# A change to a kernel

A Trainium2 kernel in Tile for eight cores. Each change is traced through the code before it is run; then its result is given, and at the end why.

## The inputs

From the reference program:

~~~python
kernel_name = 'mk_sandwich_d2_jaxref_r8_bdbc2e'
~~~

The reference program's inputs, by name, type and shape, before any split over the cores:

~~~text
L0_attn_hidden_states: bfloat16 [16, 256, 128]
L0_attn_Wq: bfloat16 [128, 128]
L0_attn_bq: bfloat16 [128]
L0_attn_Wk: bfloat16 [128, 128]
L0_attn_bk: bfloat16 [128]
L0_attn_Wv: bfloat16 [128, 128]
L0_attn_bv: bfloat16 [128]
L0_attn_Wo: bfloat16 [128, 128]
L0_attn_bo: bfloat16 [128]
L0_attn_ln_w: bfloat16 [128]
L0_attn_ln_b: bfloat16 [128]
L0_ffn_shared_w1: bfloat16 [512, 128]
L0_ffn_shared_w2: bfloat16 [128, 512]
L0_ffn_experts_w1: bfloat16 [8, 512, 128]
L0_ffn_experts_w2: bfloat16 [8, 128, 512]
L0_ffn_gate_w: bfloat16 [8, 128]
L1_attn_w_v: bfloat16 [128, 128]
L1_attn_b_v: bfloat16 [128]
L1_attn_w_wqk: bfloat16 [128, 256]
L1_attn_b_wqk: bfloat16 [256]
L1_attn_w_qk: bfloat16 [128, 256]
L1_attn_b_qk: bfloat16 [256]
L1_attn_w_out: bfloat16 [128, 128]
L1_attn_b_out: bfloat16 [128]
L1_attn_w_pos_embedding: bfloat16 [127]
L1_attn_pos_embedding: bfloat16 [511]
L1_ffn_Wr: bfloat16 [128, 16]
L1_ffn_Wg: bfloat16 [16, 128, 64]
L1_ffn_Wu: bfloat16 [16, 128, 64]
L1_ffn_Wd: bfloat16 [16, 64, 128]
L1_ffn_Sg: bfloat16 [128, 128]
L1_ffn_Su: bfloat16 [128, 128]
L1_ffn_Sd: bfloat16 [128, 128]
~~~

## The kernel

This version passes the check below. Parts that the changes do not touch are left out, as marked.

~~~python
from itertools import zip_longest
import numpy as np
import concourse.bass as bass
import concourse.tile as tile
from concourse import mybir
F32 = mybir.dt.float32
BF = mybir.dt.bfloat16
ACT = mybir.ActivationFunctionType
OP = mybir.AluOpType
AX = mybir.AxisListType
PSUM = bass.MemoryType.PSUM
EPS = 1e-5
NB = 2
S = 256
D = 128
NH = 16
HD = 8
def input_shard_spec():
    eight = ("core_a", "core_b", "hbm")
    return {
        "L0_attn_hidden_states": (eight, None, None),
        "L0_ffn_experts_w1": (eight, None, None),
        "L0_ffn_experts_w2": (eight, None, None),
    }
# ... lines 25 to 37 left out
class Net:
    def __init__(self, tc, ins, outs):
        self.tc, self.nc, self.outs = tc, tc.nc, outs
        self.starting, self.sides, self.rest, self.stT, self.loT = [], [], [None] * NB, [None] * NB, [None] * NB
        self.xT, self.G, self.CT, self.qk1 = [None] * NB, [None] * NB, [None] * NB, [None] * NB
        self.good, self.defer, self.gated, self.ahead, self.late, self.weighed, self.shift, self.qkw = None, 0, 0, 40, 0, 0, [None] * NB, [None] * NB
        self.ins = {k: v[tuple(slice(None) for _ in v.shape)] for k, v in ins.items()}
    def load(self, cp):
        nc, ins = self.nc, self.ins
        t = lambda shape, dt, name: cp.tile(shape, dt, name=name)
        sync, act, gp = nc.sync, nc.scalar, nc.gpsimd
# ... lines 49 to 137 left out
        self.rz = t([128, NB, 4, 32], F32, "rz")
        self.x1 = [t([128, 2, D], F32, f"xres{b}") for b in range(NB)]
    def prep_small(self):
        nc = self.nc
        ps = self.pp.tile([128, 128], BF, name="prep_ps", tag="ps1")
        nc.tensor.transpose(ps[:], self.gw[:], self.ident)
        nc.vector.tensor_copy(self.gwt[:], ps[:, 0:8])
        pf = self.pp.tile([128, 4], F32, name="flip_ps", tag="ps1")
        nc.tensor.matmul(pf[:, 0:3], self.flip, self.bq4r[:, 4:7], start=True, stop=True)
        nc.vector.tensor_copy(self.bq4[:], self.bq4r[:, 0:4])
        nc.vector.tensor_copy(self.posb[:, 0:1], pf[:, 1:2])
        nc.vector.tensor_copy(self.posb[:, 1:2], pf[:, 0:1])
        nc.vector.tensor_copy(self.posb[:, 2:3], pf[:, 2:3])
    def prep_w(self, e, a0, a1):
        ps = self.pp.tile([128, a1 - a0, 128], BF, name="prepw_ps", tag="ps1")
        for a in range(a0, a1):
            c = a % 4
            src = self.w2n[:, e].rearrange("p (q c) -> p c q", c=4)[:, c] if a >= 4 else self.w1n[:, e, c]
            self.nc.tensor.transpose(ps[:, a - a0], src, self.ident)
        return ps[:].rearrange("p a q -> p (a q)")
    def prepare(self):
        yield 4.0
        for half in range(2):
            ps = self.prep_w(1, 4 * half, 4 * half + 4)
            self.nc.vector.tensor_copy(self.wt[1][:, half].rearrange("p c q -> p (c q)"), ps)
            yield 1.4
        self.prep_small()
    def spread(self):
        with self.tc.collective(replica_groups=[list(range(8))], shared_outs=[self.wall[:]], sems=1) as cc:
            (recv,) = cc.sems
            flat = lambda a: a.rearrange("p a c q -> p (a c q)")
            cc.remote_dma_broadcast_einops(self.wall[:].rearrange("p r a c q -> p r (a c q)"), flat(self.wt[0][:]), remote_sem=recv, repeat="R p f -> S p R f")
            cc.wait_inc(recv, 16, acquire=[self.wall[:]])
    def weights(self, e, half):
        return self.wt[1][:, half] if e == 8 else self.wall[:, e, half]
    def stats(self, y, n, tag):
        nc, wp = self.nc, self.wp
        st = wp.tile([128, n, 6], F32, name="bnst", tag=tag + "st")
        mv = wp.tile([128, n, 2], F32, name="bnmv", tag=tag + "mv")
        for i in range(n):
            nc.vector.bn_stats(st[:, i], y[i])
        for i in range(n):
            nc.vector.bn_aggr(mv[:, i], st[:, i])
        return mv
    def urgent(self, b):
        if b is None:
            return self.tc.high_priority(offset=1)
        return self.tc.high_priority(offset=800 if b and self.ahead > 40 else -self.defer)
    def rstd(self, b, mv, tag):
        nc, wp = self.nc, self.wp
        rs = wp.tile([128, 2], F32, name="rs", tag=tag + "rs")
        ve = wp.tile([128, 2], F32, name="ve", tag=tag + "ve")
        (nc.vector if b or self.ahead <= 40 else nc.gpsimd).tensor_scalar(ve[:], mv[:, :, 1], EPS, None, OP.add)
        nc.gpsimd.tensor_tensor(rs[:], ve[:], self.nhalf, OP.pow)
        return rs
    def add_ln(self, b, y, x_in):
        nc, wp = self.nc, self.wp
        with self.urgent(b if self.ahead > 40 else None):
            mv = self.stats(y, 2, "a")
            rs = self.rstd(b, mv, "a")
        yield 1.9
        for i in range(2):
            with self.urgent(b):
                nc.vector.scalar_tensor_tensor(self.x1[b][:, i], y[i], rs[:, i:i + 1], x_in[:, i], OP.mult, OP.add)
        if self.shift[b] is None:
            self.shift[b] = wp.tile([128, 2], F32, name=f"shift{b}", bufs=1)
            nc.gpsimd.tensor_tensor(self.shift[b][:], mv[:, :, 0], rs[:], OP.mult)
        else:
            sh = wp.tile([128, 2], F32, name="sh", tag="sh")
            nc.gpsimd.tensor_tensor(sh[:], mv[:, :, 0], rs[:], OP.mult)
            nc.gpsimd.tensor_tensor(self.shift[b][:], self.shift[b][:], sh[:], OP.add)
    def ln(self, b):
        nc, wp = self.nc, self.wp
        with self.urgent(b if self.ahead > 40 else None):
            mv = self.stats([self.x1[b][:, i] for i in range(2)], 2, "b")
            return mv, self.rstd(b, mv, "b")
    def spin(self, n, out):
        for _ in range(n):
            self.nc.tensor.matmul(out, self.wt[1][:, 0, 0], self.wt[1][:, 0, 0:2].rearrange("p c q -> p (c q)")[:, 0:out.shape[-1]], start=True, stop=True)
    def attend(self, b, qT, kz, v1, bias=None, before=None, lag=3):
# ... lines 218 to 221 left out
        def weigh(n):
            for kt, gp, jp, ex in todo[:n]:
                for gg in range(2):
                    for jj in range(2):
                        h = 4 * (2 * gp + gg) + 2 * jp + jj
                        for qt in range(2):
                            nc.tensor.matmul(av[:, qt, h], ex[:, gg, jj, qt * 128:(qt + 1) * 128], v1[:, kt, h],
                                             start=state["first"], stop=True, skip_group_check=True)
                            state["first"] = False
            del todo[:n]
        for c in range(8):
            kt, gp, jp = c // 4, c % 2, (c // 2) % 2
            sim = self.bp.tile([128, 2, 2, S], F32, name="sim", tag="big")
# ... lines 235 to 239 left out
            ex = self.wp.tile([128, 2, 2, S], BF, name="ex", tag="ex", bufs=6)
            nc.scalar.activation(ex[:], sim[:], ACT.Exp, bias=0.0 if bias is None else bias[:, kt:kt + 1])
            todo.append((kt, gp, jp, ex))
            for do in (before or {}).get(c, ()):
                do()
            if c % 2 and c >= lag:
                if av is None:
                    av = self.pp.tile([128, 2, NH, HD + 1], F32, name="av", tag=f"ps{b}")
                weigh(2 if c < 7 else len(todo) - 2)
            yield 0.904
        self.rest[b] = lambda: (weigh(len(todo)), av)[1]
    def tick(self, dt):
        for side in self.sides:
            side[0] -= dt
        while self.sides:
            side = min(self.sides, key=lambda s: s[0])
            if side[0] > 0:
                break
            self.advance(side)
    def advance(self, side):
        with self.tc.high_priority(offset=self.ahead if side[2] is None else side[2]):
            dt = next(side[1], None)
        if dt is None:
            self.sides.remove(side)
        else:
            side[0] += dt
    def launch(self, gen, ahead=None):
        self.starting.append([0, gen, ahead])
    def run(self, main):
        for dt in main:
            self.tick(dt)
        for side in self.starting:
            self.sides.append(side)
            self.advance(side)
        self.starting = []
    def until(self, ready):
        while not ready():
            self.tick(max(0, min(s[0] for s in self.sides)))
    def normalise(self, av, rz, out):
        nc = self.nc
        nc.vector.reciprocal(rz, av[:, :, :, HD])
        nc.vector.tensor_tensor(out, av[:, :, :, 0:HD], rz.unsqueeze(3).broadcast_to([128, 2, NH, HD]), OP.mult)
    def transpose2(self, b, src, dst):
        nc = self.nc
        ps = self.pp.tile([128, 2, 128], BF, name="tp", tag=f"ps{b}")
        for i in range(2):
            nc.tensor.transpose(ps[:, i], src[:, i], self.ident)
        with self.urgent(self.ahead > 40 or None):
            nc.vector.tensor_copy(dst, ps[:].rearrange("p i q -> p (i q)"))
    def start(self):
        nc, wp = self.nc, self.wp
        T = 4
        x = self.x_bf[:].rearrange("p b i d -> p (b i) d")
        both = lambda name, shape, dt=F32: [wp.tile(shape, dt, name=f"{name}{b}", bufs=1) for b in range(NB)]
        mv = wp.tile([128, T, 2], F32, name="mv0", bufs=1)
        dummy = self.dummy = wp.tile([128, 2], F32, name="dummy", bufs=1)
        st, sd, rs = both("st0", [128, 2, 6]), both("sdn", [128, 2]), both("rsn", [128, 2])
        xi, xT = both("xi", [128, 2, D], BF), both("xT0", [128, S], BF)
        ss, nrm, rn = both("ss0", [128, 2, 32]), both("nrm0", [128, 2, 32]), both("rn0", [128, 2, 32])
        qk = both("qk0", [128, 2, 2 * D], BF)
# ... lines 300 to 302 left out
        for b in range(NB):
            for i in range(2):
                nc.vector.bn_stats(st[b][:, i], x[:, 2 * b + i])
            for i in range(2):
                nc.vector.bn_aggr(mv[:, 2 * b + i], st[b][:, i])
            nc.scalar.activation(sd[b][:], mv[:, 2 * b:2 * b + 2, 1], ACT.Sqrt, bias=self.epsc[:, 1:2], scale=1.0 + EPS)
        def scaled(b, i):
            nc.vector.tensor_scalar(xi[b][:, i], x[:, 2 * b + i], mv[:, 2 * b + i, 0:1], rs[b][:, i:i + 1], OP.subtract, OP.mult)
        def flipped(b):
            ps = self.pp.tile([128, 2, 128], BF, name="xps", tag=f"ps{b}")
            for i in range(2):
                nc.tensor.transpose(ps[:, i], xi[b][:, i], self.ident)
            return ps
        def affine(b, ps):
            nc.vector.tensor_scalar(xT[b][:], ps[:].rearrange("p i q -> p (i q)"), self.lnwbf[:, 0:1], self.lnwbf[:, 1:2], OP.mult, OP.add)
        def bias(b):
            for i in range(2):
                nc.tensor.matmul(qkv[b][:, i, 0:3 * D], self.row0[0:1], self.bqkv[:], start=True, stop=False)
        def project(b, i):
            nc.tensor.matmul(qkv[b][:, i, 0:3 * D], xT[b][:, i * 128:(i + 1) * 128], self.wqkv[:].rearrange("p a d -> p (a d)"), start=False, stop=True)
        qkv = [self.bp.tile([128, 2, 512], F32, name="qkvps", tag="big") for _ in range(NB)]
        nc.vector.reciprocal(rs[0][:], sd[0][:])
        for i in range(2):
            scaled(0, i)
        xps = flipped(0)
        bias(0)
        nc.vector.tensor_copy(self.lnwbf[:], self.lnwb[:])
        nc.vector.reciprocal(rs[1][:], sd[1][:])
        scaled(1, 0)
        affine(0, xps)
# ... lines 333 to 336 left out
        affine(1, xps)
        bias(1)
        for i in range(2):
            project(1, i)
        def squares(b, i):
            sq = wp.tile([128, 2 * D], F32, name="sq0", bufs=3)
            nc.scalar.activation(sq[:], qkv[b][:, i, 0:2 * D], ACT.Square)
            return sq
        def sums(b, i, sq):
            nc.vector.reduce_sum(ss[b][:, i], sq[:].rearrange("p (h d) -> p h d", d=HD), axis=AX.X)
        def values(b):
            for i in range(2):
                nc.scalar.copy(self.v1[0][b][:, i, :, 0:HD], qkv[b][:, i, 2 * D:3 * D].rearrange("p (h d) -> p h d", d=HD))
        def norms(b):
            nc.scalar.activation(nrm[b][:], ss[b][:], ACT.Sqrt)
        def divided(b, i):
            nc.vector.reciprocal(rn[b][:, i], nrm[b][:, i])
            nc.vector.scalar_tensor_tensor(qk[b][:, i].rearrange("p (h d) -> p h d", d=HD), rn[b][:, i].unsqueeze(2).broadcast_to([128, 32, HD]), 1e12,
                                           qkv[b][:, i, 0:2 * D].rearrange("p (h d) -> p h d", d=HD), OP.min, OP.mult)
        def turned(b):
            tps = self.pp.tile([128, 2, 2, 128], BF, name="qkT", tag=f"ps{b}")
# ... lines 358 to 360 left out
            qT = wp.tile([128, S], BF, name=f"qT0_{b}", bufs=1)
            kz = wp.tile([128, 4, S], BF, name=f"kz0_{b}", bufs=1)
            nc.vector.tensor_copy(qT[:], tps[:, 0].rearrange("p i q -> p (i q)"))
            kT = tps[:, 1].rearrange("p i q -> p (i q)").unsqueeze(1)
            for j in (0, 2):
                nc.vector.tensor_tensor(kz[:, j:j + 2], kT.broadcast_to([128, 2, S]), self.selm[:, j:j + 2], OP.mult)
            self.qT0[b], self.kz0[b] = qT, kz
            self.q0[b] = qT
        sd0 = wp.tile([128, T], F32, name="sd0", bufs=1)
# ... lines 370 to 375 left out
        values(0)
        nc.scalar.activation(sd0[:], mv[:, :, 1], ACT.Sqrt, bias=self.epsc[:, 0:1])
        values(1)
        sums(1, 0, sq[1][0])
# ... lines 380 to 390 left out
        def second():
            yield 2.5
            turned(1)
            gp = nc.gpsimd
            nm = wp.tile([128, T], F32, name="nm0", bufs=1)
            rs0 = wp.tile([128, T], F32, name="rs0", bufs=1)
            L = wp.tile([128, T, D], F32, name="L", bufs=1)
            self.Lh = wp.tile([128, T, D], BF, name="Lh", bufs=1)
            self.Ll = wp.tile([128, T, D], BF, name="Ll", bufs=1)
            nc.vector.reciprocal(rs0[:], sd0[:])
            gp.tensor_scalar(nm[:], mv[:, :, 0], -1.0, None, OP.mult)
            for i in range(T):
                gp.tensor_scalar(L[:, i], x[:, i], nm[:, i:i + 1], rs0[:, i:i + 1], OP.add, OP.mult)
                gp.tensor_tensor(L[:, i], L[:, i], self.bo[:], OP.add)
                gp.tensor_copy(self.Lh[:, i], L[:, i])
                gp.tensor_tensor(self.Ll[:, i], L[:, i], self.Lh[:, i], OP.subtract)
        self.sides.append([0, second(), None])
    def settle(self, b, stage, name, wait=1.8):
        wp = self.wp
# ... lines 410 to 412 left out
        st = wp.tile([128, 2, NH, HD], BF, name=f"state{name}", tag="state")
        with self.tc.high_priority(offset=800 if stage == 3 and b else 1):
            self.normalise(av, self.rz[:, b, stage].rearrange("p (q h) -> p q h", q=2), st[:])
        yield 0.9
        sT = wp.tile([128, S], BF, name=f"stateT{name}", tag="stateT")
        self.transpose2(b, st[:].rearrange("p q h d -> p q (h d)"), sT[:])
        self.stT[b] = sT
        yield 1.6 if stage == 3 and b == 0 else 0.7
    def l0_step(self, b, step):
        yield from self.attend(b, self.qT0[b], self.kz0[b], self.v1[0][b])
        self.launch(self.l0_after1(b) if step == 0 else self.l0_after2(b))
    def l0_after1(self, b):
        self.qT0[b] = None
        yield from self.settle(b, 0, "1")
        self.qT0[b] = self.stT[b]
    def l0_after2(self, b):
        nc = self.nc
        yield from self.settle(b, 1, "2")
        sT = self.stT[b]
        ops = self.pp.tile([128, 2, D], F32, name="ops", tag=f"ps{b}")
        for i in range(2):
            nc.tensor.matmul(ops[:, i], self.ident, self.Lh[:, 2 * b + i], start=True, stop=False)
            nc.tensor.matmul(ops[:, i], self.ident, self.Ll[:, 2 * b + i], start=False, stop=False)
            nc.tensor.matmul(ops[:, i], sT[:, i * 128:(i + 1) * 128], self.wo[:], start=False, stop=True)
        yield from self.add_ln(b, [ops[:, i] for i in range(2)], self.x_bf[:, b])
        yield from self.normed_T(b, True)
        yield from self.l0_gate(b)
    def normed_T(self, b, split):
        nc, wp = self.nc, self.wp
        mv, rs = self.ln(b)
        yield 1.9
        hi = wp.tile([128, 2, D], BF, name="xhi", tag="xhi")
        xT = wp.tile([128, S], BF, name="xTn", tag="xTn")
        for i in range(2):
            with self.urgent(b):
                nc.vector.tensor_scalar(hi[:, i], self.x1[b][:, i], mv[:, i, 0:1], rs[:, i:i + 1], OP.subtract, OP.mult)
        if self.weighed == NB and self.flag is not None:
            floor = wp.tile([128, 1], F32, name="floor1", bufs=1)
            nc.vector.tensor_scalar(floor[:], hi[:, 1, 0:1], 0.0, 1e-26, OP.mult, OP.add)
            self.check_last(self.flag, floor[:, 0:1])
            self.flag = None
        if split:
            nm = wp.tile([128, 2], F32, name="nmx", tag="nmx")
            xn = wp.tile([128, 2, D], F32, name="xn", tag="xn")
            if b and self.ahead > 40:
                nc.gpsimd.tensor_scalar(nm[:, 1:2], mv[:, 1, 0:1], rs[:, 1:2], -1.0, OP.mult, OP.mult)
                nc.scalar.activation(xn[:, 1], self.x1[b][:, 1], ACT.Identity, bias=nm[:, 1:2], scale=rs[:, 1:2])
                nc.gpsimd.tensor_scalar(xn[:, 0], self.x1[b][:, 0], mv[:, 0, 0:1], rs[:, 0:1], OP.subtract, OP.mult)
            else:
                nc.gpsimd.tensor_scalar(nm[:], mv[:, :, 0], -1.0, None, OP.mult)
                for i in range(2):
                    nc.gpsimd.tensor_scalar(xn[:, i], self.x1[b][:, i], nm[:, i:i + 1], rs[:, i:i + 1], OP.add, OP.mult)
        yield 0.9 + self.late
        bank = self.pp.tile([128, 512], F32, name="xnps", tag=f"ps{b}")
        ps = bank[:, 0:128].bitcast(BF).rearrange("p (i q) -> p i q", i=2)
        if split and b == 0 and self.qk1[0] is None:
            self.spin(4, bank[:, 256:512])
        for i in range(2):
            nc.tensor.transpose(ps[:, i], hi[:, i], self.ident)
        if not split:
            nc.vector.tensor_copy(xT[:].rearrange("p (q i) -> p i q", i=2), ps)
            self.xT[b] = xT
            yield 0.7 + self.late
            return
        with self.tc.high_priority(offset=800):
            nc.vector.tensor_copy(xT[:], ps.rearrange("p i q -> p (i q)"))
        self.xT[b] = xT
        if self.weighed and self.good is None and self.flag is not None:
            floor = wp.tile([128, 1], F32, name="floor", bufs=1)
            nc.gpsimd.tensor_scalar(floor[:], xT[:, 0:1], 0.0, 1e-26, OP.mult, OP.add)
            self.check_first(floor[:, 0:1])
        lo = wp.tile([128, 2, D], BF, name="xlo", tag="xlo")
        loT = wp.tile([128, S], BF, name="xloT", tag="xloT")
        nc.vector.tensor_tensor(lo[:], xn[:], hi[:], OP.subtract)
        last = b and self.ahead > 40
        yield 0.5 if last else 0.9
        while self.ahead > 40 and self.weighed < NB:
            yield 0.1
        self.transpose2(b, lo, loT[:])
        self.loT[b] = loT
        yield 0.1 if last else 0.7
    def gate_logits(self, b, w, n):
        nc = self.nc
        ps = self.pp.tile([128, 2, n], F32, name="glps", tag=f"ps{b}")
        for i in range(2):
            for a, x in enumerate((self.xT[b], self.loT[b])):
                nc.tensor.matmul(ps[:, i], x[:, i * 128:(i + 1) * 128], w[:], start=(a == 0), stop=(a == 1))
        return ps
    def l0_gate(self, b):
        nc, wp = self.nc, self.wp
        lg = self.gate_logits(b, self.gwt, 8)
        m8 = wp.tile([128, 2, 8], F32, name="m8", tag="m8")
        mid = wp.tile([128, 2], F32, name="mid", tag="mid")
        th = wp.tile([128, 2, 8], F32, name="th8", tag="th8")
        G = wp.tile([128, 2, 8], F32, name="G", tag="G")
        for i in range(2):
            nc.vector.max(m8[:, i], lg[:, i])
        nc.vector.tensor_tensor(mid[:], m8[:, :, 0], m8[:, :, 1], OP.add)
        nc.vector.tensor_scalar(mid[:], mid[:], -0.5, None, OP.mult)
        yield 1.0
        for i in range(2):
            nc.scalar.activation(th[:, i], lg[:, i], ACT.Tanh, bias=mid[:, i:i + 1])
        nc.vector.tensor_scalar(th[:], th[:], 0.5, 0.5, OP.mult, OP.add)
        for i in range(2):
            nc.vector.scalar_tensor_tensor(G[:, i], lg[:, i], m8[:, i, 1:2], th[:, i], OP.is_ge, OP.mult)
        self.G[b] = G
    def l0_ffn(self, b):
        nc, wp = self.nc, self.wp
        xT = self.xT[b]
        acc = [wp.tile([128, D], F32, name="facc", tag=f"facc{i}") for i in range(2)]
        todo = []
        def down(k, yp):
            e, hs = todo[k]
            for i in range(2):
                for c in range(4):
                    nc.tensor.matmul(yp[:, i], hs[:, c, i * 128:(i + 1) * 128], self.weights(e, 1)[:, c], start=(c == 0), stop=(c == 3))
        def add(k, yp):
            e = todo[k][0]
            if e == 8:
                for i in range(2):
                    nc.vector.tensor_copy(acc[i][:], yp[:, i])
            else:
                for i in range(2):
                    nc.vector.scalar_tensor_tensor(acc[i][:], yp[:, i], self.G[b][:, i, e:e + 1], acc[i][:], OP.mult, OP.add)
        for n, e in enumerate((8, 0, 1, 2, 3, 4, 5, 6, 7)):
            hp = self.fp[(n + b) % 2].tile([128, 4, S], F32, name="hp", tag="hp")
            if n == 0 and b == 0:
                self.spin(3, hp[:, 0])
            for c in range(4):
                nc.tensor.matmul(hp[:, c], self.weights(e, 0)[:, c], xT[:], start=True, stop=True)
            hs = wp.tile([128, 4, S], BF, name="hs", tag="hs", bufs=5)
            nc.scalar.activation(hs[:], hp[:], ACT.Silu)
            todo.append((e, hs))
            k = n - 2
            if k >= 0:
                if k == 0 or k % 2:
                    yp = self.fy.tile([128, 2, 2, D], F32, name="yp", tag="yp")
                down(k, yp[:, (k + 1) % 2])
                if k == 0:
                    add(0, yp[:, 1])
                elif k % 2 == 0:
                    self.until(lambda: self.G[b] is not None)
                    for m in (k - 1, k):
                        add(m, yp[:, (m + 1) % 2])
            yield 1.07
        self.xT[b] = None
        if b:
            yp = self.fy.tile([128, 2, 2, D], F32, name="yp", tag="yp")
            for k in (7, 8):
                down(k, yp[:, k - 7])
        def rest():
            last = yp
            if b == 0:
                yield 1.0
                last = self.pp.tile([128, 2, 2, D], F32, name="yplast", tag=f"ps{b}")
# ... lines 568 to 571 left out
            for k in (7, 8):
                add(k, last[:, k - 7])
            yield 2.0 * b
            yield from self.l1_pre(b, acc)
        self.launch(rest())
    def l1_pre(self, b, acc):
        nc, wp = self.nc, self.wp
        yield from self.add_ln(b, [a[:] for a in acc], self.x1[b][:])
        yield from self.normed_T(b, False)
        xT = self.xT[b]
        v1, vlh = self.v1[1][b], self.vlh[b]
        qT, kz = [None, None], [None, None]
        def project(a, bank):
            w = self.wwqk if a else self.wgqk
            pq = self.pp.tile([128, 2, S], F32, name="pq", tag=f"ps{bank}")
            for c in (1, 0):
                nc.tensor.matmul(pq[:, c], w[:, c * D:(c + 1) * D], xT[:], start=True, stop=True)
            return pq
        def split(a, pq):
            bi = 0 if a else 2
            kb = wp.tile([128, S], BF, name="kb", tag=f"kb{a}")
            nc.vector.tensor_scalar(kb[:], pq[:, 1], self.bq4[:, bi + 1:bi + 2], None, OP.add)
            q = wp.tile([128, S], BF, name="q1", tag=f"q1{a}")
            if b == 0:
                nc.scalar.activation(q[:], pq[:, 0], ACT.Identity, bias=self.bq4[:, bi:bi + 1])
            else:
                nc.vector.tensor_scalar(q[:], pq[:, 0], self.bq4[:, bi:bi + 1], None, OP.add)
            k = wp.tile([128, 4, S], BF, name="k1", tag=f"k1{a}")
            nc.vector.tensor_tensor(k[:], kb[:].unsqueeze(1).broadcast_to([128, 4, S]), self.selm[:], OP.mult)
            qT[a], kz[a] = q, k
        pq1 = project(1, b)
# ... lines 603 to 606 left out
        vp = self.pp.tile([128, 2, D], F32, name="v1ps", tag="ps1")
        for i in range(2):
            nc.tensor.matmul(vp[:, i], xT[:, i * 128:(i + 1) * 128], self.wv1[:], start=True, stop=True)
        if b == 0:
            split(1, pq1)
            nc.scalar.activation(self.dummy[:, 0:1], self.dummy[:, 1:2], ACT.Exp)
            self.qkw[b] = (qT[1], kz[1])
        for i in range(2):
            nc.vector.tensor_tensor(v1[:, i, :, 0:HD], vp[:, i].rearrange("p (h d) -> p h d", d=HD),
                                    self.b1v[:].rearrange("p (h d) -> p h d", d=HD), OP.add)
        for hf in range(2):
            hs = slice(hf * 64, (hf + 1) * 64)
            nc.gpsimd.tensor_copy(vlh[hs, :, :, hf], v1[hs])
        yield 0.9 + self.late
        split(0, project(0, b))
        self.qk1[b] = (qT, kz)
    def l1_attn(self, b):
        nc, wp = self.nc, self.wp
# ... lines 625 to 627 left out
        for gp in range(2):
            sim = self.bp.tile([128, 2, 2, 4, 64], F32, name="wsim", tag="big")
# ... lines 630 to 637 left out
            ex = wp.tile([128, 2, 2, 4, 64], BF, name="wex", tag="wex")
            nc.scalar.activation(ex[:], sim[:], ACT.Exp, bias=self.posb[:, 2:3], scale=HD ** -0.5)
            exs.append(ex)
            yield 1.0
        self.until(lambda: self.qk1[b] is not None)
        qT, kz = self.qk1[b]
        wT = wp.tile([128, S], BF, name="wT", tag="wT")
        wst = wp.tile([128, 2, NH, HD], BF, name="wst", tag="wst")
        def weigh():
            wav = self.pp.tile([128, NH, 2, HD + 1], F32, name="wav", tag=f"ps{b}")
            for gp in range(2):
                for i in range(2):
                    for gg in range(2):
                        for j in range(4):
                            h = 4 * (2 * gp + gg) + j
                            nc.tensor.matmul(wav[64 * i:64 * i + 64, h], exs[gp][:, gg, i, j], vlh[:, i, h].rearrange("p a d -> p (a d)"),
                                             start=(gp + gg + j == 0), stop=True, skip_group_check=True)
            rzw = self.rz[:, b, 2].rearrange("p (f h) -> p h f", f=2)
            with self.tc.high_priority(offset=600):
                nc.vector.reciprocal(rzw, wav[:, :, :, HD])
                nc.vector.tensor_tensor(wst[:].rearrange("p f h d -> p h f d"), wav[:, :, :, 0:HD], rzw.unsqueeze(3).broadcast_to([128, NH, 2, HD]), OP.mult)
        def turn():
            wps = self.pp.tile([128, 2, 128], BF, name="wtp", tag=f"ps{b}")
            for f in range(2):
                nc.tensor.transpose(wps[:, f], wst[:, f].rearrange("p h d -> p (h d)"), self.ident)
            with self.tc.high_priority(offset=600):
                nc.vector.tensor_copy(wT[:].rearrange("p (i f q) -> p f i q", i=2, f=2), wps[:].rearrange("p f (i q) -> p f i q", i=2))
        yield from self.attend(b, qT[0], kz[0], v1, bias=self.posb, before={1: [weigh], 4: [turn]}, lag=5)
        self.xT[b] = None
        self.launch(self.l1_after(b, wT))
    def l1_after(self, b, wT):
        nc, wp = self.nc, self.wp
        yield from self.settle(b, 3, "3", 1.8 if b == 0 else 0)
        self.weighed += 1
        sT = self.stT[b]
        ops = self.pp.tile([128, 2, D], F32, name="ops1", tag=f"ps{b}")
        for i in range(2):
            nc.tensor.matmul(ops[:, i], self.row0, self.b1o[:], start=True, stop=False)
            for a, z in enumerate((wT, sT)):
                nc.tensor.matmul(ops[:, i], z[:].rearrange("p (q i) -> p i q", i=2)[:, i], self.wout[:], start=False, stop=(a == 1))
        yield from self.add_ln(b, [ops[:, i] for i in range(2)], self.x1[b][:])
        yield from self.normed_T(b, True)
        yield from self.l1_gate(b)
    def check_first(self, floor):
        gp, wp = self.nc.gpsimd, self.wp
        rz = self.rz[:].rearrange("p b s n -> p (b s n)")
        n = 32 * 7
        lo = wp.tile([128, n], F32, name="in_lo", bufs=1)
        hi = wp.tile([128, n], F32, name="in_hi", bufs=1)
        self.good = wp.tile([128, 60], F32, name="in_range", bufs=1)
        gp.tensor_scalar(lo[:], rz[:, 0:n], floor, None, OP.is_gt)
        gp.tensor_scalar(hi[:], rz[:, 0:n], 1e26, None, OP.is_lt)
        gp.tensor_tensor(lo[:], lo[:], hi[:], OP.mult)
        gp.tensor_tensor(lo[:, 0:112], lo[:, 0:112], lo[:, 112:224], OP.mult)
        gp.tensor_tensor(lo[:, 0:56], lo[:, 0:56], lo[:, 56:112], OP.mult)
        gp.tensor_tensor(self.good[:, 0:28], lo[:, 0:28], lo[:, 28:56], OP.mult)
    def check_last(self, flag, floor):
        vec, good = self.nc.vector, self.good
        rz = self.rz[:, 1, 3]
        one = self.wp.tile([128, 1], F32, name="all_in", bufs=1)
        vec.tensor_scalar(good[:, 28:60], rz, floor, None, OP.is_gt)
        vec.scalar_tensor_tensor(good[:, 28:60], rz, 1e26, good[:, 28:60], OP.is_lt, OP.mult)
        vec.tensor_reduce(one[:], good[:], axis=AX.X, op=OP.min)
        vec.tensor_copy(flag, one[:].broadcast_to([128, 2]))
    def count(self, flags):
        nc, wp = self.nc, self.wp
        ps = self.pp.tile([128, 8], F32, name="good_ps", tag="ps0")
        nc.tensor.matmul(ps[0:1, :], self.ones[:, 0:1], flags, start=True, stop=True)
        least = wp.tile([1, 1], mybir.dt.int32, name="least", bufs=1)
        nc.vector.tensor_reduce(least[:], ps[0:1, :], axis=AX.X, op=OP.min)
        return least
    def key_rows(self):
        nc, wp = self.nc, self.wp
        ps = self.sp.tile([128, 4, S], F32, name="rows_ps", tag="sim")
        dg = wp.tile([128, 3, 128], BF, name="dg", bufs=1)
        for a in range(3):
            nc.vector.tensor_scalar(dg[:, a], self.ident, self.posb[:, a:a + 1], None, OP.mult)
            nc.tensor.matmul(ps[:, a, 0:128], self.ones[:], dg[:, a], start=True, stop=True)
        self.grow = wp.tile([128, 1, S], F32, name="grow", bufs=1)
        self.wrow = wp.tile([128, 2, S], F32, name="wrow", bufs=1)
        for a in range(2):
            nc.vector.tensor_copy(self.grow[:, 0, a * 128:(a + 1) * 128], ps[:, a, 0:128])
        nc.vector.memset(self.wrow[:], -1e30)
        for qt in range(2):
            for hf in range(2):
                w = 2 * qt + hf
                nc.vector.tensor_copy(self.wrow[64 * hf:64 * hf + 64, qt, 64 * w:64 * w + 64], ps[64 * hf:64 * hf + 64, 2, 0:64])
    def attend_max(self, b, qT, kz, v1, bias=None, scale=1.0):
        nc, wp = self.nc, self.wp
        av = self.pp.tile([128, 2, NH, HD + 1], F32, name="avm", tag=f"ps{b}")
        for qt in range(2):
            for g in range(4):
                r = slice(32 * g, 32 * g + 32)
                sim = self.sp.tile([128, 4, S], F32, name="simm", tag="sim")
                for j in range(4):
                    nc.tensor.matmul(sim[:, j], qT[r, qt * 128:(qt + 1) * 128], kz[r, j, :], start=True, stop=True)
                z = wp.tile([128, 4, S], F32, name="zm", tag="zm")
                if bias is None:
                    nc.vector.tensor_copy(z[:], sim[:])
                else:
                    row = bias[:, min(qt, bias.shape[1] - 1)]
                    nc.vector.scalar_tensor_tensor(z[:], sim[:], scale, row.unsqueeze(1).broadcast_to([128, 4, S]), OP.mult, OP.add)
                nm = wp.tile([128, 4], F32, name="nmm", tag="nmm")
                nc.vector.reduce_max(nm[:], z[:], axis=AX.X)
                nc.vector.tensor_scalar(nm[:], nm[:], -1.0, None, OP.mult)
                ex = wp.tile([128, 4, S], BF, name="exm", tag="exm")
                for j in range(4):
                    nc.scalar.activation(ex[:, j], z[:, j], ACT.Exp, bias=nm[:, j:j + 1])
                pt = self.sp.tile([128, 4, 2, 128], BF, name="exps", tag="ext")
                for j in range(4):
                    for kt in range(2):
                        nc.tensor.transpose(pt[:, j, kt], ex[:, j, kt * 128:(kt + 1) * 128], self.ident)
                exT = wp.tile([128, 4, 2, 128], BF, name="exTm", tag="exTm")
# ... lines 751 to 756 left out
    def window_max(self, b):
        wp = self.wp
        qT, kz = self.qk1[b]
        av = self.attend_max(b, qT[1], kz[1], self.v1[1][b], self.wrow, HD ** -0.5)
        wst = wp.tile([128, 2, NH, HD], BF, name="wstm", tag="wstm")
        self.normalise(av, self.rz[:, b, 2].rearrange("p (q h) -> p q h", q=2), wst[:])
        wT = wp.tile([128, S], BF, name="wTm", tag="wTm")
        self.transpose2(b, wst[:].rearrange("p q h d -> p q (h d)"), wT[:])
        return wT
    def again(self, mine):
        tc = self.tc
        self.xT, self.G, self.CT, self.qk1 = [None] * NB, [None] * NB, [None] * NB, [None] * NB
        self.shift = [None] * NB
        drain = lambda: self.until(lambda: not self.sides)
        with tc.psum_pool(name="safe0", bufs=2) as self.sp:
            self.key_rows()
            for b in range(NB):
                for after, qT in ((self.l0_after1, self.q0[b]), (self.l0_after2, None)):
                    av = self.attend_max(b, qT or self.stT[b], self.kz0[b], self.v1[0][b])
                    self.rest[b] = lambda av=av: av
                    for _ in after(b):
                        pass
        with tc.psum_pool(name="safea", bufs=1) as fa, tc.psum_pool(name="safeb", bufs=1) as fb, tc.psum_pool(name="safey", bufs=2) as self.fy:
            self.fp = (fa, fb)
            for b in range(NB):
                self.run(self.l0_ffn(b))
            drain()
        with tc.psum_pool(name="safe1", bufs=2) as self.sp:
            for b in range(NB):
                wT = self.window_max(b)
# ... lines 787 to 789 left out
                for _ in self.l1_after(b, wT):
                    pass
        with tc.psum_pool(name="safeg", bufs=1) as self.bp:
            for b in range(NB):
                self.run(self.l1_up(b, mine[b]))
            drain()
    def l1_gate(self, b):
        nc, wp = self.nc, self.wp
        lg = self.gate_logits(b, self.wr, 16)
        self.gated = b
        m8 = wp.tile([128, 2, 8], F32, name="m8b", tag="m8")
        nm = wp.tile([128, 2], F32, name="nm", tag="nm")
        th = wp.tile([128, 2, 16], F32, name="th16", tag="th16")
        zs = wp.tile([128, 2], F32, name="zs", tag="zs")
        mk = wp.tile([128, 2, 16], F32, name="mk", tag="mk")
        C = self.Cpad[b]
        with self.urgent(self.ahead > 40 or None):
            for i in range(2):
                nc.vector.max(m8[:, i], lg[:, i])
            nc.vector.tensor_scalar(nm[:], m8[:, :, 0], -0.5, None, OP.mult)
        if not b:
            yield 0.3
        for i in range(2):
            nc.scalar.activation(th[:, i], lg[:, i], ACT.Tanh, bias=nm[:, i:i + 1], scale=0.5)
        for i in range(2):
            nc.vector.tensor_scalar(mk[:, i], lg[:, i], m8[:, i, 1:2], None, OP.is_ge)
        nc.vector.tensor_scalar(th[:], th[:], -0.5, 0.5, OP.mult, OP.add)
        nc.vector.reciprocal(th[:], th[:])
        nc.vector.reduce_sum(zs[:], th[:], axis=AX.X)
        nc.vector.scalar_tensor_tensor(mk[:], th[:], -1.0, mk[:], OP.add, OP.mult)
        nc.vector.tensor_scalar(zs[:], zs[:], -16.0, None, OP.add)
        nc.vector.reciprocal(zs[:], zs[:])
        nc.vector.tensor_tensor(C[:, :, 0:16], mk[:], zs[:].unsqueeze(2).broadcast_to([128, 2, 16]), OP.mult)
        yield 2.3 if b else 4.4
        CT = wp.tile([128, S], BF, name="CT", tag="CT")
        self.transpose2(b, C, CT[:])
        self.CT[b] = CT
    def l1_up(self, b, mine, done=None):
        nc, wp = self.nc, self.wp
        xT = self.xT[b]
        bank = lambda name: self.bp.tile([128, 2, S], F32, name=name, tag="fin", bufs=4)
        x1f = wp.tile([128, 2, D], F32, name="x1f", tag="x1f")
        for i in range(2):
            nc.gpsimd.tensor_scalar(x1f[:, i], self.x1[b][:, i], self.shift[b][:, i:i + 1], None, OP.subtract)
        p = wp.tile([128, 9, S], BF, name="p1", tag="p1")
        h = wp.tile([128, 8, S], BF, name="h1", tag="h1")
        for (c0, c1) in ((8, 9), (0, 2), (2, 4), (4, 6), (6, 8)):
            n = c1 - c0
            g, u = bank("g1"), bank("u1")
            for dst, w in ((g, self.wg), (u, self.wu)):
                for c in range(c0, c1):
                    nc.tensor.matmul(dst[:, c - c0], w[:, 2 * c:2 * c + 2].rearrange("p a f -> p (a f)"), xT[:], start=True, stop=True)
            sg = wp.tile([128, 2, S], BF, name="sg", tag="sg", bufs=3)
            nc.scalar.activation(sg[:, 0:n], g[:, 0:n], ACT.Silu)
            if n == 2:
                us = wp.tile([128, 2, S], BF, name="us", tag="us", bufs=3)
                nc.scalar.copy(us[:], u[:])
                u = us
            with self.tc.high_priority(offset=1):
                nc.vector.tensor_tensor(p[:, c0:c1], u[:, 0:n], sg[:, 0:n], OP.mult)
            yield 0.6 if b else 1.0
        self.launch(self.l1_down(b, p, h, x1f, bank, mine, done), 1)
    def l1_down(self, b, p, h, x1f, bank, mine, done):
        nc, wp = self.nc, self.wp
        while self.CT[b] is None:
            yield 0.1
        CT = self.CT[b]
        yp = [self.pp.tile([128, D], F32, name="yp1", tag=f"ps{i}") if b else self.bp.tile([128, D], F32, name="yp1", tag=f"yp{i}") for i in range(2)]
        def down(c, src):
            for i in range(2):
                nc.tensor.matmul(yp[i][:], src[:, i * 128:(i + 1) * 128], self.wd[:, c], start=(c == 8), stop=(c == 6))
# ... lines 861 to 865 left out
        for c in order:
# ... lines 867 to 869 left out
            if c >= 4:
                cs = wp.tile([128, 2, S], BF, name="cs", tag="cs")
                nc.scalar.copy(cs[:], cb[:])
                cb = cs
            cbs.append(cb)
        yield 0.8 if b else 0.6
        with self.tc.high_priority(offset=300 * b):
            for c, cb in zip(order, cbs):
                nc.vector.tensor_tensor(h[:, c:c + 2], cb[:], p[:, c:c + 2], OP.mult)
        yield 0.0 if b else 0.3
        for c in (0, 4, 2, 6):
            down(c + 1, h[:, c + 1])
            down(c, h[:, c])
            yield 0.5 if b else 0.2
        st = wp.tile([128, 2, 6], F32, name="bnst", tag="ast")
        mv = wp.tile([128, 2, 2], F32, name="bnmv", tag="amv")
        for i in range(2):
            nc.vector.bn_stats(st[:, i], yp[i][:])
        for i in range(2):
            nc.vector.bn_aggr(mv[:, i], st[:, i])
        with self.urgent(b or None):
            rs = self.rstd(b, mv, "a")
        t = wp.tile([128, 2, D], F32, name="lnt2", tag="lnt")
        for i in range(2):
            nc.vector.tensor_scalar(t[:, i], yp[i][:], mv[:, i, 0:1], None, OP.subtract)
        for i in range(2):
            nc.vector.scalar_tensor_tensor(mine[:, i], t[:, i], rs[:, i:i + 1], x1f[:, i], OP.mult, OP.add)
        if done is not None:
            done()
def kernel(tc, ins, outs):
    nc = tc.nc
    out = outs[0]
    net = Net(tc, ins, outs)
    with tc.sbuf_pool(name="const", bufs=1) as cp:
        net.load(cp)
        width = [2 * D + 2, 2 * D]
        packed = [cp.tile([128, width[b]], BF, name=f"mine{b}") for b in range(NB)]
        net.flag = packed[0][:, 2 * D:2 * D + 2]
        mine = [packed[b][:, 0:2 * D].rearrange("p (i d) -> p i d", i=2) for b in range(NB)]
        every = [cp.tile([128, 8, width[b]], BF, name=f"every{b}") for b in range(NB)]
        def send(b):
            with tc.collective(replica_groups=[list(range(8))], shared_outs=[every[b][:]], sems=1) as cc:
                (recv,) = cc.sems
                cc.remote_dma_broadcast_einops(every[b][:], packed[b][:], remote_sem=recv, repeat="R p f -> S p R f")
                cc.wait_inc(recv, 16, acquire=[every[b][:]])
        def store(b, eng):
            eng.dma_start(out=out[:, :, :].rearrange("(r b) (p i) d -> b p r (i d)", b=NB, i=2)[b], in_=every[b][:, :, 0:2 * D])
        def finish(b):
            if b:
                store(0, nc.scalar)
            send(b)
            if b:
                store(1, nc.sync)
        with tc.sbuf_pool(name="work", bufs=2) as wp, tc.psum_pool(name="ps", bufs=1) as pp:
            net.wp, net.pp = wp, pp
            order = tc.manual_schedule(engines={mybir.EngineType.PE})
            with tc.psum_pool(name="big", bufs=3) as bp:
                net.bp = bp
                order.__enter__()
                tables = tc.manual_schedule(engines={mybir.EngineType.Activation})
                tables.__enter__()
                with tc.manual_schedule(engines={mybir.EngineType.DVE}):
                    net.start()
                net.sides.append([0, net.prepare(), None])
                for step in range(2):
                    for b in range(NB):
                        net.until(lambda: net.qT0[b] is not None)
                        net.run(net.l0_step(b, step))
            with tc.psum_pool(name="ffa", bufs=1, reuse_waits="tile") as fa, tc.psum_pool(name="ffny", bufs=2, reuse_waits="tile") as fy, \
                    tc.psum_pool(name="ffb", bufs=1, reuse_waits="tile") as fb:
                net.fp, net.fy, net.late, net.ahead, net.defer = (fa, fb), fy, 1.0, 15, 14
                for b in range(NB):
                    net.until(lambda: net.xT[b] is not None)
                    net.run(net.l0_ffn(b))
            with tc.psum_pool(name="big1", bufs=3, reuse_waits="tile") as bp:
                net.bp, net.late, net.ahead, net.defer = bp, 0, 40, 0
                net.until(lambda: net.qk1[0] is not None)
                for b in range(NB):
                    net.until(lambda: net.qkw[b] is not None)
                    net.run(net.l1_attn(b))
            with tc.psum_pool(name="fin", bufs=1, reuse_waits="tile") as bp:
                net.bp, net.ahead = bp, 400
                for b in range(NB):
                    net.until(lambda: net.xT[b] is not None)
                    net.until(lambda: net.flag is None or b == 0)
                    net.run(net.l1_up(b, mine[b], lambda b=b: finish(b)))
                net.until(lambda: not net.sides)
                least = net.count(every[0][:, :, 2 * D])
                tables.__exit__(None, None, None)
                order.__exit__(None, None, None)
            worst = nc.values_load(least[0:1, 0:1], min_val=0, max_val=128)
            with tc.If(worst < 128):
                net.again(mine)
                for b in range(NB):
                    send(b)
                    store(b, nc.sync)
~~~

## The check

Each version is built for the chip and then run in the instruction-level simulator with its race detector on. The run must end, and the outputs must be finite and agree with the reference within bounds. A version can fail by a data race, a semaphore race, a deadlock, NaN or inf, wrong values, a read of memory that it has not written, or a refusal by the build. The simulator fills memory that was never written with NaN and refuses most reads of bytes that still belong to an earlier tile. Tile gives a tile its slot at its first write; tiles of one tag take their slots in the order in which the code first writes them, while other ready work may be reordered; a deadlock over slots is found when the kernel is built.

## Change 1, to the kernel above

~~~diff
--- before.py
+++ after.py
@@ -446,11 +446,6 @@
         for i in range(2):
             with self.urgent(b):
                 nc.vector.tensor_scalar(hi[:, i], self.x1[b][:, i], mv[:, i, 0:1], rs[:, i:i + 1], OP.subtract, OP.mult)
-        if self.weighed == NB and self.flag is not None:
-            floor = wp.tile([128, 1], F32, name="floor1", bufs=1)
-            nc.vector.tensor_scalar(floor[:], hi[:, 1, 0:1], 0.0, 1e-26, OP.mult, OP.add)
-            self.check_last(self.flag, floor[:, 0:1])
-            self.flag = None
         if split:
             nm = wp.tile([128, 2], F32, name="nmx", tag="nmx")
             xn = wp.tile([128, 2, D], F32, name="xn", tag="xn")
@@ -477,13 +472,19 @@
         with self.tc.high_priority(offset=800):
             nc.vector.tensor_copy(xT[:], ps.rearrange("p i q -> p (i q)"))
         self.xT[b] = xT
-        if self.weighed and self.good is None and self.flag is not None:
+        if self.weighed == NB and self.flag is not None:
+            floor = wp.tile([128, 1], F32, name="floor1", bufs=1)
+            nc.gpsimd.tensor_scalar(floor[:], xT[:, 0:1], 0.0, 1e-26, OP.mult, OP.add)
+            self.check_last(self.flag, floor[:, 0:1])
+            self.flag = None
+        if self.weighed == 1 and self.good is None and self.flag is not None:
             floor = wp.tile([128, 1], F32, name="floor", bufs=1)
             nc.gpsimd.tensor_scalar(floor[:], xT[:, 0:1], 0.0, 1e-26, OP.mult, OP.add)
             self.check_first(floor[:, 0:1])
         lo = wp.tile([128, 2, D], BF, name="xlo", tag="xlo")
         loT = wp.tile([128, S], BF, name="xloT", tag="xloT")
-        nc.vector.tensor_tensor(lo[:], xn[:], hi[:], OP.subtract)
+        with self.urgent(b if self.ahead > 40 else None):
+            nc.vector.tensor_tensor(lo[:], xn[:], hi[:], OP.subtract)
         last = b and self.ahead > 40
         yield 0.5 if last else 0.9
         while self.ahead > 40 and self.weighed < NB:
@@ -695,8 +696,11 @@
         vec, good = self.nc.vector, self.good
         rz = self.rz[:, 1, 3]
         one = self.wp.tile([128, 1], F32, name="all_in", bufs=1)
-        vec.tensor_scalar(good[:, 28:60], rz, floor, None, OP.is_gt)
-        vec.scalar_tensor_tensor(good[:, 28:60], rz, 1e26, good[:, 28:60], OP.is_lt, OP.mult)
+        hi = self.wp.tile([128, 32], F32, name="in_hi1", bufs=1)
+        gp = self.nc.gpsimd
+        gp.tensor_scalar(good[:, 28:60], rz, floor, None, OP.is_gt)
+        gp.tensor_scalar(hi[:], rz, 1e26, None, OP.is_lt)
+        gp.tensor_tensor(good[:, 28:60], good[:, 28:60], hi[:], OP.mult)
         vec.tensor_reduce(one[:], good[:], axis=AX.X, op=OP.min)
         vec.tensor_copy(flag, one[:].broadcast_to([128, 2]))
     def count(self, flags):
@@ -829,8 +833,14 @@
         xT = self.xT[b]
         bank = lambda name: self.bp.tile([128, 2, S], F32, name=name, tag="fin", bufs=4)
         x1f = wp.tile([128, 2, D], F32, name="x1f", tag="x1f")
-        for i in range(2):
-            nc.gpsimd.tensor_scalar(x1f[:, i], self.x1[b][:, i], self.shift[b][:, i:i + 1], None, OP.subtract)
+        if b:
+            ns = wp.tile([128, 2], F32, name="nshift", tag="nshift")
+            nc.gpsimd.tensor_scalar(ns[:], self.shift[b][:], -1.0, None, OP.mult)
+            for i in range(2):
+                nc.scalar.activation(x1f[:, i], self.x1[b][:, i], ACT.Identity, bias=ns[:, i:i + 1])
+        else:
+            for i in range(2):
+                nc.gpsimd.tensor_scalar(x1f[:, i], self.x1[b][:, i], self.shift[b][:, i:i + 1], None, OP.subtract)
         p = wp.tile([128, 9, S], BF, name="p1", tag="p1")
         h = wp.tile([128, 8, S], BF, name="h1", tag="h1")
         for (c0, c1) in ((8, 9), (0, 2), (2, 4), (4, 6), (6, 8)):
@@ -893,7 +903,7 @@
         for i in range(2):
             nc.vector.tensor_scalar(t[:, i], yp[i][:], mv[:, i, 0:1], None, OP.subtract)
         for i in range(2):
-            nc.vector.scalar_tensor_tensor(mine[:, i], t[:, i], rs[:, i:i + 1], x1f[:, i], OP.mult, OP.add)
+            (nc.vector if b else nc.gpsimd).scalar_tensor_tensor(mine[:, i], t[:, i], rs[:, i:i + 1], x1f[:, i], OP.mult, OP.add)
         if done is not None:
             done()
 def kernel(tc, ins, outs):
~~~

### Trace

1. The hunks in order.
 - a: `normed_T` loses the `check_last` block that followed the `hi` writes.
 - b: `normed_T` gains that block after `self.xT[b] = xT`. Its floor is read from `xT[:, 0:1]` on gpsimd. The `check_first` condition becomes `self.weighed == 1`, and the `lo` subtract is wrapped in `self.urgent(...)`.
 - c: `check_last` moves two compares to gpsimd, with a new tile `in_hi1` [128,32] F32.
 - d: `l1_up` for b=1 forms `x1f` on ScalarE from a new tile `nshift` [128,2].
 - e: the last write of `mine` goes to gpsimd for b=0.
 No PSUM tag, hand-written semaphore or bank index changes.

2. Hunks a and b: could `check_last` now be traced while `self.good` is None? The generator clocks decide. `l1_after(0)` is launched at time 0, when `l1_attn(0)` ends. If the unseen part of `settle` yields its `wait` of 1.8 once, the yields are 1.8, 0.9 and 1.6, and `weighed` becomes 1 at 4.3. `add_ln` then yields 1.9 and `normed_T` yields 1.9 and 0.9, so `xT[0]` is reached at 9.0. `l1_attn(1)` takes at least 2 × 1.0 + 8 × 0.904 = 9.23, and only then launches `l1_after(1)`. That generator still yields about 0.9 and 0.7 before `self.weighed += 1`. So `weighed` is 1 at `xT[0]`, `check_first` runs and `good` exists. The margin is about 1.8. The omitted lines of `settle` and `l1_attn` were not seen; the figures rest on the printed yields.

3. Does `check_last` run at all, and once? In `normed_T(1, True)`, `weighed` is 2 and `flag` is set, so the new block runs and sets `self.flag = None`. The `check_first` test after it sees `weighed == 1` false. Outside `again`, layer-0 calls have `weighed` 0, and `l1_pre` calls with `split` False return before the block. Inside `again`, `weighed` goes to 3 and 4 and `flag` is None, so neither check repeats. The bufs=1 tiles `floor1`, `in_hi1` and `all_in` are therefore each written for one tile only.

4. Does the flag still reach `packed[0]` before `send(0)` is traced? The send reads all 258 columns, and the flag occupies 256:258. Let W be the moment `weighed` becomes 2. The flag is written at W + 1.9 + 1.9 + 0.9 = W + 4.7, formerly W + 3.8. `send(0)` comes from `done()` at the end of `l1_down(0)`, which first loops on `while self.CT[b] is None`. `CT[0]` needs `normed_T(0)` to leave `while self.ahead > 40 and self.weighed < NB`, then yields 0.7, 0.3 and 4.4, giving W + 5.4 or later. `l1_down(0)` then yields 0.6, 0.3 and four times 0.2, which puts the send near W + 7.1. The flag is 2.4 earlier. Should the `lo` loop of b=0 still be at its 0.9 yield at W, the send only gets later.

5. Does `net.until(lambda: net.flag is None or b == 0)` still end? For b=1 the previous line waits on `xT[1]`; the same generator step that sets it goes on to `check_last` and clears the flag, with no yield between them. The loop is left at once.

6. Hunk b's operands: `floor` reads bf16 `xT` in SBUF on gpsimd, the same instruction as in `check_first`. `xT` was written just above by `nc.vector.tensor_copy(xT[:], ...)`, and Tile orders that read across engines. `lo` gets only a priority. Its arguments are `b` when `ahead` is 400, otherwise None, and both paths of `urgent` exist. `xn` and `hi` precede it in the code, and the `xlo` tiles keep their code order.

7. Hunk c: `rz` is `self.rz[:, 1, 3]`, 32 F32 columns written by the reciprocal in `settle(1, 3, ...)`, in SBUF. `good[:, 28:60]` is filled by `is_gt`, `hi` by `is_lt`, and their product is written in place with matching shapes. `good[:, 0:28]` is filled by `check_first`, so `tensor_reduce` over 60 columns reads no unwritten column. The value matches the old fused form: 1 only where both comparisons hold. The floor is 1e-26 for finite `xT`, as before. Do the chained gpsimd instructions cross Q7 cores? The Trainium skill's GPSIMD page says each core serves its own 16 partitions, and the hazard needs a read of partitions that another core wrote. These are all lane to lane.

8. Hunk d: ACT runs under `tables = tc.manual_schedule(...)`, so `activation(x1f...)` heads the ACT instructions of `l1_up(1)`. Its inputs are `x1[1]` (vector, in `add_ln`) and `ns` (gpsimd, from `shift[1]`). `shift[1]` was last updated in `l1_after(1)`, already traced. Could a cycle arise? Neither `x1[1]` nor `shift[1]` depends on a later ACT instruction, so the ACT queue may stall but proceeds. The `x1f` tag has two slots from `work`, and b=0 and b=1 take one each. `nshift` holds 8 bytes per partition. The sign is right: Identity(x1 + (−shift)) equals x1 − shift. An F32 [128,1] bias with Identity already occurs in `split`. Identity is a filler in every table set by the Trainium skill's ScalarE page. In `again` the third `x1f` write waits for the first tile's reader, which is earlier in the code.

9. Hunk e: `nc.gpsimd.scalar_tensor_tensor(mine[:, i], t[:, i], rs[:, i:i + 1], x1f[:, i], OP.mult, OP.add)` for b=0. `t` and `x1f` are F32 in `wp`, `rs` is [128,2] in `wp`, and `mine` is bf16 in `packed[0]`. None lies in PSUM, which gpsimd may not touch; the `yp` reads remain on vector. The opcode has no earlier gpsimd use in the printed code, and hunk c splits its own fused form, so acceptance by the build is a question. The Trainium skill does not say that gpsimd lacks it, and no printed line refuses it. Arithmetic and rounding to bf16 follow the same formula. `send(0)` reads `packed[0]` after this write under Tile's tracking; in `again` the explicit `send(b)` follows too.

10. Weighing. The trace order of the flag (W + 4.7 against W + 7.1) and of `good` (9.0 against 10.8) both hold. No unwritten byte, slot cycle or changed value was found. The riskiest new access is the gpsimd `scalar_tensor_tensor`; its operands close by being SBUF tiles written earlier under the same names, and the remaining doubt is whether the build takes that opcode there. The riskiest moved access is the flag, closed by `while self.CT[b] is None`. The forecast is a pass, with a build refusal the likeliest way to be mistaken.

Verdict before the run: it passes the check (chance of passing: 79 in 100).

### Result

The version was refused by the build.

~~~text
ValueError: I-2315: Engine Pool is invalid for TensorScalarPtr instruction. Must be DVE. A scalar_tensor_tensor runs only on the Vector engine (DVE), and the compiler refuses the program. Use nc.vector.scalar_tensor_tensor
~~~

## Trying a fix

The message refuses a TensorScalarPtr instruction on engine Pool and says that `scalar_tensor_tensor` must run on DVE. Step 9 left that opcode as an open doubt. Hunk e sets it off: in `l1_down`, `(nc.vector if b else nc.gpsimd).scalar_tensor_tensor(mine[:, i], ...)` picks gpsimd when `b` is 0, once for each of the two values of `i`. Every other printed `scalar_tensor_tensor` names the vector engine, and hunk c already split its own. A repair has to form `t * rs + x1f` on gpsimd from instructions that Pool takes. A `tensor_scalar` multiply by the pointer `rs` followed by a `tensor_tensor` add does so and keeps the move that the hunk intended; a return to vector would undo it.

~~~diff
--- before.py
+++ after.py
@@ -904,5 +904,9 @@
             nc.vector.tensor_scalar(t[:, i], yp[i][:], mv[:, i, 0:1], None, OP.subtract)
         for i in range(2):
-            (nc.vector if b else nc.gpsimd).scalar_tensor_tensor(mine[:, i], t[:, i], rs[:, i:i + 1], x1f[:, i], OP.mult, OP.add)
+            if b:
+                nc.vector.scalar_tensor_tensor(mine[:, i], t[:, i], rs[:, i:i + 1], x1f[:, i], OP.mult, OP.add)
+            else:
+                nc.gpsimd.tensor_scalar(t[:, i], t[:, i], rs[:, i:i + 1], None, OP.mult)
+                nc.gpsimd.tensor_tensor(mine[:, i], t[:, i], x1f[:, i], OP.add)
         if done is not None:
             done()
~~~

Both replacement forms already occur on gpsimd in the kernel: `tensor_scalar` with a pointer scalar, and `tensor_tensor` with F32 inputs and a bf16 output for `self.Ll`. The product stays F32 in `t`, in place and lane to lane, so no new tile or space is needed and only `mine` is rounded to bf16. The build stopped early, so a fault in the ScalarE order of hunk d or in the flag's timing could still be hidden. The trace argues against both, and a pass is likely. Chance of passing: 88 in 100.

The patched version passed the check.

The patched version passed the check, so both replacement instructions are accepted on Pool; it was not run on a chip. For the check, the patch cures the fault, and it gives up only the fused form for `b == 0`. The forecast's "F32 inputs" for `self.Ll` is false: `self.Lh` is BF. No run tested the other hunks alone.

## Why change 1 failed

The rule that decides the case comes from the message: a `scalar_tensor_tensor` runs only on the Vector engine, whatever the shapes, dtypes and memory of its operands and whatever the order of events. Before the change, this line named `nc.vector` for both values of `b`, and that choice of engine alone protected it.

On a chip. The build refuses this version, so no program exists and nothing reaches a chip.

The trace in hindsight. Step 9 reached the place and raised the right question, "acceptance by the build is a question". It then answered only that nothing it had read refuses the opcode there, which leans on the absence of a rule. Step 10 closed only the operands and named a build refusal as the likeliest way to be mistaken, yet it forecast a pass; that forecast is the false step.

The printed code held the hint: no `scalar_tensor_tensor` was issued on gpsimd before the change, and when hunk c moved the compares of `check_last` there it split the fused form into `gp.tensor_scalar` and `gp.tensor_tensor`. Step 9 noted both signs. They deserved far more weight than "the remaining doubt".

Steps 2 to 8 found no fault, and the patched version keeps the lines that they examined. The times in steps 2 and 4 rest on the printed yields and, in step 2, also on a yield of 1.8 that it assumes in the left-out lines of `settle`, so its closing words "the figures rest on the printed yields" say too much. The left-out lines of `l1_attn` and `l1_down` were not seen either, and the result does not test the times separately.

To carry over. When a change moves an instruction to another engine, check that the engine accepts that opcode, apart from its operands. A `scalar_tensor_tensor` moved from `nc.vector` to `nc.gpsimd` is refused by the build, and a fused form split elsewhere in the same change is a sign to look.
